# A change to a kernel

A Trainium2 kernel in raw Bass. Each change is traced through the code before it is run; then its result is given, and at the end why.

## The inputs

From the reference program:

~~~python
kernel_name = 'mk_adaln_attn_ffn_d1_seqx_r4_61bf44'
~~~

The reference program's inputs, by name, type and shape:

~~~text
x: float32 [32, 64, 256]
itok_B_0_7: int32 [32]
itok_B_0_8: int32 [32]
L0_cond_weight: float32 [8, 256, 256]
L0_cond_bias: float32 [8, 256]
L0_attn_Wq: float32 [256, 256]
L0_attn_bq: float32 [256]
L0_attn_Wk: float32 [256, 256]
L0_attn_bk: float32 [256]
L0_attn_Wv: float32 [256, 256]
L0_attn_bv: float32 [256]
L0_attn_Wo: float32 [256, 256]
L0_attn_bo: float32 [256]
L0_attn_alpha: float32 [16, 5]
L0_attn_phi: float32 [16, 5]
L0_attn_temperature: float32 [1]
L0_attn_gamma: float32 [256]
L0_attn_beta: float32 [256]
L0_cond2_W1: float32 [10, 256, 64]
L0_cond2_b1: float32 [10, 64]
L0_cond2_W2: float32 [10, 64, 256]
L0_cond2_b2: float32 [10, 256]
L0_cond2_gamma: float32 [10, 256]
L0_cond2_beta: float32 [10, 256]
L0_ffn_wf: float32 [256, 256]
L0_ffn_uf: float32 [256, 256]
L0_ffn_bf: float32 [256]
L0_ffn_wi: float32 [256, 256]
L0_ffn_ui: float32 [256, 256]
L0_ffn_bi: float32 [256]
L0_ffn_wc: float32 [256, 256]
L0_ffn_uc: float32 [256, 256]
L0_ffn_bc: float32 [256]
L0_ffn_wo: float32 [256, 256]
L0_ffn_uo: float32 [256, 256]
L0_ffn_bo: float32 [256]
L0_ffn_in_c: float32 [256]
~~~

## The kernel

This version passes the check below. Parts that the changes do not touch are left out, as marked.

~~~python
import math
from contextlib import ExitStack
import concourse.bass as bass
from concourse import mybir
P = 128
F32 = mybir.dt.float32
I32 = mybir.dt.int32
ALU = mybir.AluOpType
ACT = mybir.ActivationFunctionType
B, L, D = 32, 64, 256
KC = D // P
H, HD = 16, 16
# ... lines 13 to 30 left out
FREQS = (31.0, 37.0, 41.0, 43.0, 47.0)
NSUB, NLANG = 8, 10
EPS_LN, EPS_W = 1e-5, 1e-10
GATES = 3
WC_COLS = KC * D + KC
WA_COLS = KC * A + 2 * KC
W2_COLS = D + 1
TURN_BITS = 20
TURN = float(1 << TURN_BITS)
PI_LOW = 3.1415925
ROUND = 1.5 * 2.0 ** 23
TWO_PI_HI = 6.28125
TWO_PI_LO = 2 * math.pi - TWO_PI_HI
C_BQ, C_BK = 0, 2
C_TEMP = 4
C_ALPHA = 5
C_PHI = C_ALPHA + NP * NF
C_COLS = C_PHI + NP * NF
GCOLS = GATES * P
ON_ACT = [2, 2, 3, 3, 3, 4, 3, 4, 3, 4, 3, 4, 3, 4, 3, 4, 3, 4, 3, 4, 3, 4, 3, 4, 3, 4, 3, 4, 3, 3, 3, 2]
ACT_BEFORE = [sum(ON_ACT[:n]) for n in range(B + 1)]
SPREAD_AT = (0, (GB - SIZES[0]) // PB * PB)
SCORE_AT = [NP * L * (GB - SIZES[0])] + [0] * (NG - 1)
UCOLS = NP * L
SCORES_FIRST = [True] + [False] * (NG - 1)
# ... lines 56 to 67 stand in the diff
    return range(k * per, (k + 1) * per)
def unit_at(n):
    g = GROUP[n]
    return SCORE_AT[g] + (n - FIRST[g]) * UCOLS
def score_tiles(g, c):
    return FIRST[g] + c * SIZES[g] // 2
def tiles_for(n):
    g = GROUP[n]
    c, k = divmod(pairs_of(n)[-1], PC)
    return score_tiles(g, c) + SIZES[g] // 2 - 1 + k // 2
def last_unit_in(lo, hi, g):
    return max((m + 1 for m in range(FIRST[g]) if unit_at(m) < hi and unit_at(m) + UCOLS > lo), default=0)
def count(parts, q):
    return sum(k <= q and k % 2 == q % 2 for k in parts)
def wait(eng, sem, value):
    if value > 0:
        eng.wait_ge(sem, value)
def build(nc, x_in, xt_in, ids_in, small_in, cond_in, down_in, up_in, rows_in, wq_in, wk_in, wv_in, bv_in, wo_in,
          gate_w_in, gate_u_in, gate_b_in, c0_in, c0t_in, wout_in, uout_in, eye_in, out):
    with ExitStack() as ctx:
        def sb(name, shape, dt=F32):
            return ctx.enter_context(nc.sbuf_tensor(name, shape, dt))
        def pb(name, shape, dt=F32):
            return ctx.enter_context(nc.psum_tensor(name, shape, dt))
        def sem(name):
# ... lines 93 to 219 left out
        def _(sp):
# ... lines 221 to 251 left out
            def store(k):
                q = TAIL[k]
# ... lines 254 to 332 left out
        def _(pool):
# ... lines 334 to 338 left out
            def shifted(q):
                k = SHIFT_BY_DMA.index(q)
                if k == 0:
                    pool.wait_ge(rest_s, 16 * len(rest_consts))
                pool.wait_ge(xt_loaded[q % 2], (q // 2 + 1) * 16)
                pool.dma_start(xt[:, q % 2], rows[:, 1:2, :].to_broadcast([P, 2, D]), accum_op=ALU.add).then_inc(xt_shifted[q % 2], 16)
            def base(q):
                pool.wait_ge(rest_loaded[q % 2], (q // 2 + 1) * 32 * PB)
                pool.wait_ge(x1_ready, q + 1)
                pool.dma_start(b2[:, q % 2], x1[:, part(q)], accum_op=ALU.add).then_inc(base_moved[q % 2], 16)
            def deviation_out(q):
                pool.wait_ge(sq_ready, q + 1)
                rooted(rs[:, q % 2, :], var[:, q % 2, :], std_ready)
            def deviation_adapted(q):
                pool.wait_ge(stat_ready, q + 1)
                rooted(rs2[:, q % 2, :], mv[:, q % 2, :, 1:2].rearrange("p j o -> p (j o)"), dev_ready)
            def doubled():
                pool.wait_ge(rest_s, 16 * len(rest_consts))
                pool.tensor_scalar(state, state, 2.0, None, ALU.mult).then_inc(state_set, 1)
            links = [0]
            pool.memset(qm[:], 0.0).then_inc(setup_pool, 1)
            pool.memset(vz[:], 0.0).then_inc(setup_pool, 1)
            pool.wait_ge(setup_pool, 2)
            for u in range(2):
                pool.memset(vz[u * L:(u + 1) * L, :, :, u, HD:HV].rearrange("p b k o -> p (b k) o"), 1.0).then_inc(setup_pool, 1)
            pool.wait_ge(setup_pool, 4)
# ... lines 365 to 401 stand in the diff
            def project(dst, w, src, oc, n, sem):
                for kc in range(KC):
                    mm = pe.matmul(dst[:, 0:n], w[:, kc, oc * P:(oc + 1) * P], src[:, kc, 0:n],
                                   start=(kc == 0), stop=(kc == KC - 1))
                mm.then_inc(sem, 1)
            def turn(dst, src, nj, sem):
                for c in range(KC):
                    for j in range(nj):
                        mm = pe.transpose(dst[:, c, j * P:(j + 1) * P], src[:, j, c * P:(c + 1) * P], eye[:, :])
                mm.then_inc(sem, 1)
            def condition(q, h):
                g = GROUP[q * PB]
                j = 2 * q - FIRST[g] // 2 + h
                if j == 0:
                    pe.wait_ge(x_loaded, g * 16 + 16)
                    wait(pe, s_copied, FIRST[g])
                    wait(pe, v_ready, g)
                pe.wait_ge(wc_loaded[j], 32 * sum(SIZES[k] > 2 * j for k in range(g + 1)))
                for kc in range(KC):
                    for row, b in halves(j):
                        mm = pe.matmul(pft[row:row + L, j, :], xg[:, kc, b * L:(b + 1) * L], wc[:, b, kc * D:(kc + 1) * D],
                                       start=(kc == 0), stop=(kc == KC - 1))
                mm.then_inc(cond_done, 1)
            def turn_tokens(g):
# ... lines 426 to 439 left out
            def values(q, h):
                g = GROUP[q * PB]
                if q == 0 and h == 0:
                    pe.wait_ge(attention_s, 16 * len(attention_consts))
                    pe.wait_ge(setup_pool, 4)
                pe.wait_ge(s_copied, FIRST[g] + SIZES[g] // (1 if SCORES_FIRST[g] else 2))
                pe.wait_ge(k_ready, g * KC + KC)
                pvw = pf[:].rearrange("p c (b n) -> p (c b) n", n=P)
                for b in range(q * PB - FIRST[g] + 2 * h, q * PB - FIRST[g] + 2 * h + 2):
                    for kc in range(KC):
                        for u in range(2):
                            mm = pe.matmul(pvw[u * L:(u + 1) * L, b, :], yT[:, kc, b * L:(b + 1) * L], wv[:, kc, u, :],
                                           start=(kc == 0), stop=(kc == KC - 1))
                mm.then_inc(v_done, 1)
            def scores(m):
                g = GROUP[2 * m]
                c, h = divmod(m - FIRST[g] // 2, SIZES[g] // 4)
                if 2 * m == FIRST[g]:
                    pe.wait_ge(k_ready, g * KC + (1 if SCORES_FIRST[g] else KC))
                if c == 1 and h == 0:
                    pe.wait_ge(k_ready, g * KC + KC)
                    if not SCORES_FIRST[g]:
                        pe.wait_ge(v_ready, g + 1)
                if h == 0 and g == 0:
                    pe.wait_ge(qm_dve, c + 1)
                    pe.wait_ge(qm_act, c + 1)
                if h == 0 and g > 0:
                    pe.wait_ge(qm_loaded, ((g - 1) * KC + c + 1) * 16 * HC)
                wait(pe, s_copied, 2 * m)
                for k in range(PB):
                    b = h * PB + k
                    for u in range(2):
                        for r in range(2):
                            mm = pe.matmul(pf[u * L:(u + 1) * L, r, k * P:(k + 1) * P], kT[r * L:(r + 1) * L, c, b * L:(b + 1) * L],
                                           qm[r * L:(r + 1) * L, b + (SPREAD_AT[c] if g == 0 else 0), u, :, :], start=True, stop=True)
                mm.then_inc(s_done, 1)
            def weighted(n):
                g = GROUP[n]
                nb, fill = SIZES[g], 2 * NP // SIZES[g]
                pe.wait_ge(w_ready, n + 1)
                if n == FIRST[g]:
                    pe.wait_ge(v_ready, g + 1)
                if n % 2 == 0:
                    wait(pe, att_ready, n // 2)
                for p in pairs_of(n):
                    at = unit(n)[:, pair_in(n, p)]
                    for b in range(nb):
                        r = slice(b % 2 * L, b % 2 * L + L)
                        col = (b // 2 * fill + p % fill) * 2 * HV
                        mm = pe.matmul(pav[r, col:col + 2 * HV], at[:, b * L:(b + 1) * L], vz[:, b, p, :, :].rearrange("p u d -> p (u d)"),
                                       start=True, stop=True)
                mm.then_inc(pv_done, 1)
            def turned(q):
                g = GROUP[q * PB]
                pe.wait_ge(att_ready, FIRST[g + 1] // 2)
                if q - 2 in HELD:
# ... lines 496 to 575 left out
            def output_part(q, j):
                pe.wait_ge(z_ready, q + 1)
                if q in HELD:
                    pe.wait_ge(s_copied, B)
                    pe.wait_ge(v_ready, NG)
                home = banks[q].rearrange("p (u d) -> p u d", d=D) if q in HELD else tiles(q)
                for kc in range(KC):
                    mm = pe.matmul(home[:, j, :], zT[:, q % 2, kc, j * P:(j + 1) * P], wout[:, kc, :],
                                   start=(kc == 0 and j == 0), stop=(kc == KC - 1), skip_group_check=True)
                if j == 1:
                    mm.then_inc(go_done, 1)
# ... lines 587 to 592 left out
            def output_sum(q):
                pe.wait_ge(hoc_ready, 1)
                pe.matmul(banks[q], eye[:, :], hoc[:, :].rearrange("p (o d) -> p o d", o=1).to_broadcast([P, 2, D]),
                          start=False, stop=True, skip_group_check=True).then_inc(tail_pe, 1)
# ... lines 597 to 605 left out
            scores(0)
            queries(0, 1)
            keys(0, 1)
            scores(1)
            values(0, 0)
            values(0, 1)
            weighted(0)
            weighted(1)
            weighted(2)
            weighted(3)
# ... lines 616 to 631 left out
            output_part(0, 0)
            output_part(0, 1)
# ... lines 634 to 649 left out
            scores(2)
            scores(3)
            values(1, 0)
            values(1, 1)
            values(2, 0)
            values(2, 1)
            weighted(4)
            weighted(5)
            weighted(6)
            weighted(7)
            scores(4)
            scores(5)
            weighted(8)
            weighted(9)
            weighted(10)
            weighted(11)
# ... lines 666 to 681 left out
            output_part(1, 0)
            output_part(1, 1)
# ... lines 684 to 706 left out
            output_part(2, 0)
            output_part(2, 1)
# ... lines 709 to 724 left out
            scores(6)
            scores(7)
            values(3, 0)
            values(3, 1)
            values(4, 0)
            values(4, 1)
            weighted(12)
            weighted(13)
            weighted(14)
            weighted(15)
            scores(8)
            scores(9)
            weighted(16)
            weighted(17)
            weighted(18)
            weighted(19)
# ... lines 741 to 754 left out
            adapter_up(3)
            turn_normed(3)
            output_part(3, 0)
            output_part(3, 1)
            input_gates(12, 0)
            input_gates(12, 1)
            state_gates(12)
            state_turned(12)
            input_gates(13, 0)
            input_gates(13, 1)
            state_gates(13)
            state_turned(13)
            input_gates(14, 0)
            input_gates(14, 1)
            state_gates(14)
            state_turned(14)
            input_gates(15, 0)
            input_gates(15, 1)
            state_gates(15)
            state_turned(15)
            turned(4)
            output_projection(4, 0)
            output_projection(4, 1)
            turn_residual(4)
# ... lines 779 to 786 stand in the diff
            state_turned(16)
            input_gates(17, 0)
            input_gates(17, 1)
            state_gates(17)
            state_turned(17)
            input_gates(18, 0)
            input_gates(18, 1)
            state_gates(18)
            state_turned(18)
            input_gates(19, 0)
            input_gates(19, 1)
            state_gates(19)
            state_turned(19)
            scores(10)
            scores(11)
            values(5, 0)
            values(5, 1)
            values(6, 0)
            values(6, 1)
            weighted(20)
            weighted(21)
            weighted(22)
            weighted(23)
            scores(12)
            scores(13)
            weighted(24)
            weighted(25)
            weighted(26)
            weighted(27)
            condition(7, 0)
            condition(7, 1)
            turn_tokens(4)
            queries(4, 0)
            keys(4, 0)
            queries(4, 1)
            keys(4, 1)
            turned(5)
            output_projection(5, 0)
            output_projection(5, 1)
            turn_residual(5)
# ... lines 827 to 834 stand in the diff
            state_turned(20)
            input_gates(21, 0)
            input_gates(21, 1)
            state_gates(21)
            state_turned(21)
            input_gates(22, 0)
            input_gates(22, 1)
            state_gates(22)
            state_turned(22)
            input_gates(23, 0)
            input_gates(23, 1)
            state_gates(23)
            state_turned(23)
            turned(6)
            output_projection(6, 0)
            output_projection(6, 1)
            turn_residual(6)
# ... lines 852 to 857 stand in the diff
            input_gates(24, 1)
            state_gates(24)
            state_turned(24)
            input_gates(25, 0)
            input_gates(25, 1)
            state_gates(25)
            state_turned(25)
            input_gates(26, 0)
            input_gates(26, 1)
            state_gates(26)
            state_turned(26)
            input_gates(27, 0)
# ... lines 870 to 883 stand in the diff
            turn_residual(7)
            adapter_down(7)
            adapter_up(7)
            turn_normed(7)
            output_part(7, 0)
            output_part(7, 1)
            input_gates(28, 0)
            input_gates(28, 1)
            state_gates(28)
            state_turned(28)
            input_gates(29, 0)
            input_gates(29, 1)
            state_gates(29)
            state_turned(29)
            input_gates(30, 0)
            input_gates(30, 1)
            state_gates(30)
            state_turned(30)
            input_gates(31, 0)
            input_gates(31, 1)
# ... lines 904 to 909 stand in the diff
        def _(act):
            def tokens(q):
                g = GROUP[q * PB]
                h = 2 * q - FIRST[g] // 2
                act.wait_ge(cond_done, FIRST[g + 1] // 2)
                act.activation(ytok[:, h:h + 2, :], pft[:, h:h + 2, :], ACT.Copy).then_inc(tok_ready, 1)
            def queries(g, c):
                n = SIZES[g] * L
                if c == 0:
                    wait(act, qm_loaded, (g - 1) * KC * 16 * HC)
                    if g == 1:
                        act.wait_ge(qm_dve, KC)
                act.wait_ge(q_done, g * KC + c + 1)
                act.activation(qT[:, c, 0:n], pf[:, 0, 0:n], ACT.Identity, scale=qs[:, 0:1], bias=bqs[:, c:c + 1]).then_inc(q_ready, 1)
            def keys(g, c):
                n = SIZES[g] * L
                act.wait_ge(k_done, g * KC + c + 1)
                if g > 0:
                    act.wait_ge(s_done, score_tiles(g - 1, c + 1) // 2)
                act.activation(kT[:, c, 0:n], pf[:, 1, 0:n], ACT.Identity, bias=scal(C_BK + c)).then_inc(k_ready, 1)
            def mask_queries(c):
                act.wait_ge(q_ready, c + 1)
                if c == 1 and SPREAD_AT[1] == 0:
                    act.wait_ge(s_done, SIZES[0] // 4)
# ... lines 934 to 990 left out
            def keep_output_part(q):
                if q == 1:
                    wait(act, sum_done, len(SUMMED))
                act.wait_ge(go_done, q + 1)
                act.activation(flat(go[:, part(q)]), pr[:, q % 2, :], ACT.Copy).then_inc(go_kept, 1)
            def gate_bias(n):
                act.activation(pg[n % 2][:, 0:GCOLS], gate_b[:, :], ACT.Copy).then_inc(bias_set, 1)
            def gates(n):
                act.wait_ge(gate_done, n + 1)
                act.activation(gat[:, 0:GCOLS], pg[n % 2][:, 0:GCOLS], ACT.Tanh).then_inc(gate_ready, 1)
                if n + 2 < B:
                    act.wait_ge(gate_ready, n + 1)
                    gate_bias(n + 2)
            def tail_tanhed(k):
                q = TAIL[k]
                if q in BY_PE:
                    act.wait_ge(tail_pe, BY_PE.index(q) + 1)
                    src = banks[q].rearrange("p (u d) -> p u d", d=D)
                else:
                    act.wait_ge(tail_sum, BY_DVE.index(q) + 1)
# ... lines 1011 to 1044 left out
            angle(0, 3)
            angle(0, 4)
            sines(0, False)
            weights(0, True)
            angle(1, 3)
            angle(1, 4)
            sines(1, True)
            weights(1, True)
            angle(2, 2)
            angle(2, 3)
            angle(2, 4)
            sines(2, True)
            weights(2, True)
            angle(3, 2)
            angle(3, 3)
            angle(3, 4)
            sines(3, True)
            weights(3, True)
            tokens(1)
            tokens(2)
            queries(1, 0)
            keys(1, 0)
            queries(1, 1)
            keys(1, 1)
            turned(0)
# ... lines 1070 to 1079 stand in the diff
            gates(3)
            copy_scores(4)
            copy_scores(5)
            copy_scores(6)
            copy_scores(7)
            angle(4, 2)
            angle(4, 3)
            angle(4, 4)
            sines(4, True)
            weights(4, True)
            angle(5, 1)
            angle(5, 2)
            angle(5, 3)
            angle(5, 4)
            sines(5, True)
            weights(5, True)
            angle(6, 2)
            angle(6, 3)
            angle(6, 4)
            sines(6, True)
            weights(6, True)
            angle(7, 1)
            angle(7, 2)
            angle(7, 3)
# ... lines 1104 to 1142 left out
            keep_output_part(1)
            gates(4)
            gates(5)
            gates(6)
            gates(7)
# ... lines 1148 to 1151 left out
            keep_output_part(2)
            gates(8)
            gates(9)
            gates(10)
            gates(11)
# ... lines 1157 to 1199 left out
            angle(18, 4)
            sines(18, True)
            weights(18, True)
            angle(19, 1)
            angle(19, 2)
            angle(19, 3)
            angle(19, 4)
            sines(19, True)
            weights(19, True)
            tokens(5)
            tokens(6)
            queries(3, 0)
            keys(3, 0)
            queries(3, 1)
            keys(3, 1)
            turned(3)
            output_bias(3)
            squares(3)
            residual_turned(3)
            keep_output_part(3)
            gates(12)
            gates(13)
            gates(14)
            gates(15)
            turned(4)
# ... lines 1225 to 1231 stand in the diff
            gates(19)
            copy_scores(20)
            copy_scores(21)
            copy_scores(22)
            copy_scores(23)
            angle(20, 2)
            angle(20, 3)
            angle(20, 4)
            sines(20, True)
            weights(20, True)
            angle(21, 1)
            angle(21, 2)
            angle(21, 3)
            angle(21, 4)
            sines(21, True)
            weights(21, True)
            angle(22, 2)
            angle(22, 3)
            angle(22, 4)
            sines(22, True)
            weights(22, True)
            angle(23, 1)
            angle(23, 2)
            angle(23, 3)
            angle(23, 4)
# ... lines 1257 to 1266 left out
            weights(24, True)
            angle(25, 1)
            angle(25, 2)
            angle(25, 3)
            angle(25, 4)
            sines(25, True)
            weights(25, True)
            angle(26, 2)
            angle(26, 3)
            angle(26, 4)
            sines(26, True)
            weights(26, True)
            angle(27, 1)
            angle(27, 2)
            angle(27, 3)
            angle(27, 4)
            sines(27, True)
            weights(27, True)
            tokens(7)
            queries(4, 0)
            keys(4, 0)
            queries(4, 1)
            keys(4, 1)
            turned(5)
# ... lines 1291 to 1297 stand in the diff
            gates(23)
            turned(6)
# ... lines 1300 to 1309 stand in the diff
            angle(28, 3)
            angle(28, 4)
            sines(28, True)
            weights(28, True)
            angle(29, 2)
            angle(29, 3)
            angle(29, 4)
            sines(29, True)
            weights(29, True)
            copy_scores(30)
            copy_scores(31)
            angle(30, 2)
            angle(30, 3)
            angle(30, 4)
            sines(30, True)
            weights(30, True)
            angle(31, 3)
# ... lines 1327 to 1332 stand in the diff
            residual_turned(7)
            gates(28)
            gates(29)
            gates(30)
            gates(31)
            tail_tanhed(0)
            tail_tanhed(1)
            tail_tanhed(2)
            tail_tanhed(3)
            tail_tanhed(4)
            tail_tanhed(5)
            tail_tanhed(6)
            tail_tanhed(7)
        @block.vector
        def _(dve):
            done = [0]
            def setup(ins):
                done[0] += 1
                ins.then_inc(setup_link, 1)
                dve.wait_ge(setup_link, done[0])
            dve.wait_ge(small_s, 16)
            setup(dve.scalar_tensor_tensor(out=qs[:, 1:2], in0=scal(C_TEMP), scalar=-1.0, in1=scal(C_TEMP), op0=ALU.mult,
                                           op1=ALU.max))
            setup(dve.tensor_scalar(qs[:, 1:2], qs[:, 1:2], 0.1, None, ALU.add))
# ... lines 1357 to 1399 left out
            def values(g):
                nb = SIZES[g]
                if g == 0:
                    dve.wait_ge(setup_pool, 4)
                dve.wait_ge(v_done, FIRST[g + 1] // 2)
                wait(dve, pv_done, FIRST[g])
                vw = pf[:].rearrange("p c (b k d) -> p (c b) k d", k=NP, d=HD)
                for u in range(2):
                    r = slice(u * L, (u + 1) * L)
                    bias = bv[r, :].rearrange("p (o k d) -> p o k d", o=1, d=HD).to_broadcast([L, nb, NP, HD])
                    op = dve.tensor_tensor(vz[r, 0:nb, :, u, 0:HD], vw[r, 0:nb], bias, ALU.add)
                op.then_inc(v_ready, 1)
# ... lines 1412 to 1475 left out
            def shifted(q):
                if q == min(k for k in range(NQ) if k not in SHIFT_BY_DMA):
                    dve.wait_ge(rest_s, 16 * len(rest_consts))
                dve.wait_ge(xt_loaded[q % 2], (q // 2 + 1) * 16)
                dve.tensor_tensor(xt[:, q % 2], xt[:, q % 2], row(1), ALU.add).then_inc(xt_ready, 1)
# ... lines 1481 to 1486 left out
            def residual_added(q):
                dve.wait_ge(x1_part, q + 1)
                if q in SHIFT_BY_DMA:
                    dve.wait_ge(xt_shifted[q % 2], 16 * count(SHIFT_BY_DMA, q))
                else:
                    dve.wait_ge(xt_ready, sum(k not in SHIFT_BY_DMA for k in range(q + 1)))
# ... lines 1493 to 1501 left out
            def base(q):
                dve.wait_ge(rest_loaded[q % 2], (q // 2 + 1) * 32 * PB)
                dve.wait_ge(x1_ready, q + 1)
                dve.tensor_tensor(b2[:, q % 2], x1[:, part(q)], b2[:, q % 2], ALU.add).then_inc(base_ready, 1)
            def adapted(q):
                if q in BASE_BY_DMA:
                    dve.wait_ge(base_moved[q % 2], 16 * count(BASE_BY_DMA, q))
                else:
                    dve.wait_ge(base_ready, sum(k not in BASE_BY_DMA for k in range(q + 1)))
# ... lines 1511 to 1533 left out
            def modulated(q):
                dve.wait_ge(nt_done, q + 1)
                wait(dve, gate_done, PB * (q - 1))
                wait(dve, z_ready, q - 1)
                wait(dve, go_done, q - 1)
                z = zT[:, q % 2].rearrange("p c (b n) -> p c b n", n=L)
                dve.tensor_tensor(z, chunks(q).rearrange("p c (b n) -> p c b n", n=L), of_language(q, 0), ALU.mult).then_inc(z_part, 1)
            def shifted_language(q):
                dve.wait_ge(z_part, q + 1)
                z = zT[:, q % 2].rearrange("p c (b n) -> p c b n", n=L)
                dve.tensor_tensor(z, z, of_language(q, 1), ALU.add).then_inc(z_ready, 1)
            def cell_step(n, step):
                if step == 0:
                    dve.wait_ge(gate_ready, n + 1)
                    if n == 0:
                        dve.wait_ge(state_set, 1)
                    else:
                        dve.wait_ge(c_ready, n)
                    dve.scalar_tensor_tensor(out=fc[:].rearrange("p k n -> p (k n)"), in0=gat[:, 0:2 * P], scalar=1.0, in1=gat[:, 2 * P:4 * P],
                                             op0=ALU.add, op1=ALU.mult).then_inc(cell, 1)
                else:
                    dve.wait_ge(cell, n + 1)
                    dve.scalar_tensor_tensor(out=state, in0=fc[:, 1, :], scalar=0.5, in1=fc[:, 0, :],
                                             op0=ALU.mult, op1=ALU.add).then_inc(c_ready, 1)
            def state_copy(n):
                dve.wait_ge(ct_done, n + 1)
                dve.tensor_scalar(cT[:].rearrange("p c n -> p (c n)"), pct[:, :], 0.5, None, ALU.mult).then_inc(ct_ready, 1)
# ... lines 1561 to 1563 left out
            def tail_added(q):
                dve.wait_ge(go_kept, q + 1)
                dve.wait_ge(hoc_ready, 1)
                dve.tensor_tensor(go[:, part(q)], go[:, part(q)], hoc[:, :].rearrange("p (o d) -> p o d", o=1).to_broadcast([P, 2, D]),
                                  ALU.add).then_inc(tail_sum, 1)
            def tail_residual(k):
                q = TAIL[k]
# ... lines 1571 to 1576 left out
            values(0)
# ... lines 1578 to 1591 left out
            add_sine(1, 1)
            add_sine(1, 2)
            add_sine(1, 3)
            add_sine(1, 4)
            divided(0, 0)
            divided(0, 1)
            divided(0, 2)
            angle(2, 0)
            angle(2, 1)
            wrap(2)
            add_sine(2, 0)
            add_sine(2, 1)
            add_sine(2, 2)
            add_sine(2, 3)
            add_sine(2, 4)
            angle(3, 0)
            angle(3, 1)
            wrap(3)
            add_sine(3, 0)
            add_sine(3, 1)
            add_sine(3, 2)
            add_sine(3, 3)
            add_sine(3, 4)
            divided(1, 0)
            divided(1, 1)
# ... lines 1617 to 1624 stand in the diff
            moments(0, 0)
            moments(0, 1)
            normalise(0)
            modulated(0)
            shifted_language(0)
            cell_step(0, 0)
            cell_step(0, 1)
            state_copy(0)
            cell_step(1, 0)
            cell_step(1, 1)
            state_copy(1)
            cell_step(2, 0)
            cell_step(2, 1)
            state_copy(2)
            cell_step(3, 0)
            cell_step(3, 1)
            state_copy(3)
            values(1)
            angle(4, 0)
            angle(4, 1)
            wrap(4)
            add_sine(4, 0)
            add_sine(4, 1)
            add_sine(4, 2)
            add_sine(4, 3)
# ... lines 1650 to 1687 left out
            wrap(9)
            add_sine(9, 0)
            add_sine(9, 1)
            add_sine(9, 2)
            add_sine(9, 3)
            add_sine(9, 4)
            divided(4, 0)
            divided(4, 1)
            divided(4, 2)
            angle(10, 0)
            angle(10, 1)
            wrap(10)
            add_sine(10, 0)
            add_sine(10, 1)
            add_sine(10, 2)
            add_sine(10, 3)
            add_sine(10, 4)
            angle(11, 0)
            wrap(11)
            add_sine(11, 0)
            add_sine(11, 1)
            add_sine(11, 2)
            add_sine(11, 3)
            add_sine(11, 4)
            divided(5, 0)
# ... lines 1713 to 1720 stand in the diff
            moments(1, 0)
            moments(1, 1)
            normalise(1)
            modulated(1)
            shifted_language(1)
            cell_step(4, 0)
            cell_step(4, 1)
            state_copy(4)
            cell_step(5, 0)
            cell_step(5, 1)
            state_copy(5)
            cell_step(6, 0)
            cell_step(6, 1)
            state_copy(6)
# ... lines 1735 to 1742 stand in the diff
            moments(2, 0)
            moments(2, 1)
            normalise(2)
            modulated(2)
            shifted_language(2)
            cell_step(8, 0)
            cell_step(8, 1)
            state_copy(8)
            cell_step(9, 0)
            cell_step(9, 1)
            state_copy(9)
            cell_step(10, 0)
            cell_step(10, 1)
            state_copy(10)
            cell_step(11, 0)
            cell_step(11, 1)
            state_copy(11)
            values(2)
            angle(12, 0)
            angle(12, 1)
            wrap(12)
            add_sine(12, 0)
            add_sine(12, 1)
            add_sine(12, 2)
# ... lines 1767 to 1806 left out
            add_sine(17, 0)
            add_sine(17, 1)
            add_sine(17, 2)
            add_sine(17, 3)
            add_sine(17, 4)
            divided(8, 0)
            divided(8, 1)
            divided(8, 2)
            angle(18, 0)
            angle(18, 1)
            wrap(18)
            add_sine(18, 0)
            add_sine(18, 1)
            add_sine(18, 2)
            add_sine(18, 3)
            add_sine(18, 4)
            angle(19, 0)
            wrap(19)
            add_sine(19, 0)
            add_sine(19, 1)
            add_sine(19, 2)
            add_sine(19, 3)
            add_sine(19, 4)
            divided(9, 0)
# ... lines 1831 to 1838 stand in the diff
            moments(3, 0)
            moments(3, 1)
            normalise(3)
            modulated(3)
            shifted_language(3)
            cell_step(12, 0)
            cell_step(12, 1)
            state_copy(12)
            cell_step(13, 0)
            cell_step(13, 1)
            state_copy(13)
            cell_step(14, 0)
            cell_step(14, 1)
            state_copy(14)
# ... lines 1853 to 1860 stand in the diff
            moments(4, 0)
            moments(4, 1)
            normalise(4)
            modulated(4)
            shifted_language(4)
            cell_step(16, 0)
            cell_step(16, 1)
            state_copy(16)
            cell_step(17, 0)
            cell_step(17, 1)
            state_copy(17)
            cell_step(18, 0)
            cell_step(18, 1)
            state_copy(18)
            cell_step(19, 0)
            cell_step(19, 1)
            state_copy(19)
            values(3)
            angle(20, 0)
            angle(20, 1)
            wrap(20)
            add_sine(20, 0)
            add_sine(20, 1)
            add_sine(20, 2)
# ... lines 1885 to 1924 left out
            add_sine(25, 0)
            add_sine(25, 1)
            add_sine(25, 2)
            add_sine(25, 3)
            add_sine(25, 4)
            divided(12, 0)
            divided(12, 1)
            divided(12, 2)
            angle(26, 0)
            angle(26, 1)
            wrap(26)
            add_sine(26, 0)
            add_sine(26, 1)
            add_sine(26, 2)
            add_sine(26, 3)
            add_sine(26, 4)
            angle(27, 0)
            wrap(27)
            add_sine(27, 0)
            add_sine(27, 1)
            add_sine(27, 2)
            add_sine(27, 3)
            add_sine(27, 4)
            divided(13, 0)
# ... lines 1949 to 1956 stand in the diff
            moments(5, 0)
            moments(5, 1)
            normalise(5)
            modulated(5)
            shifted_language(5)
            cell_step(20, 0)
            cell_step(20, 1)
            state_copy(20)
            cell_step(21, 0)
            cell_step(21, 1)
            state_copy(21)
            cell_step(22, 0)
            cell_step(22, 1)
            state_copy(22)
# ... lines 1971 to 1998 stand in the diff
            wrap(28)
            add_sine(28, 0)
            add_sine(28, 1)
            add_sine(28, 2)
            add_sine(28, 3)
            add_sine(28, 4)
            angle(29, 0)
            angle(29, 1)
            wrap(29)
            add_sine(29, 0)
            add_sine(29, 1)
            add_sine(29, 2)
            add_sine(29, 3)
            add_sine(29, 4)
            divided(14, 0)
            divided(14, 1)
            divided(14, 2)
            angle(30, 0)
            angle(30, 1)
            wrap(30)
            add_sine(30, 0)
            add_sine(30, 1)
            add_sine(30, 2)
            add_sine(30, 3)
            add_sine(30, 4)
            angle(31, 0)
            angle(31, 1)
            angle(31, 2)
            wrap(31)
            add_sine(31, 0)
            add_sine(31, 1)
            add_sine(31, 2)
            add_sine(31, 3)
            add_sine(31, 4)
# ... lines 2033 to 2040 stand in the diff
            moments(7, 0)
            moments(7, 1)
            normalise(7)
            modulated(7)
            shifted_language(7)
            cell_step(28, 0)
            cell_step(28, 1)
            state_copy(28)
            cell_step(29, 0)
            cell_step(29, 1)
            state_copy(29)
            cell_step(30, 0)
            cell_step(30, 1)
            state_copy(30)
            cell_step(31, 0)
            cell_step(31, 1)
            state_copy(31)
            state_output()
            tail_added(0)
# ... lines 2060 to 2067 stand in the diff
            tail_residual(3)
            tail_residual(4)
            tail_residual(5)
            tail_residual(6)
            tail_residual(7)
_OUT = (B * L // P, P, D)
def kernel(**inputs):
    import numpy as np
    import concourse.bacc as bacc
    from concourse.bass_utils import run_bass_kernel_spmd
    a = {k: np.asarray(v) for k, v in inputs.items()}
    def chunked(w):
        o, i = w.shape
        return w.T.reshape(i // P, P, o).transpose(1, 0, 2)
    def cols(v):
        return v.reshape(KC, P).T
    x = a["x"].reshape(B * L, KC, P).transpose(2, 1, 0)
    xt = a["x"].reshape(B * L // P, P, D)
    rows_of = np.stack([np.broadcast_to(a[n], (P, D)) for n in ("L0_attn_gamma", "L0_attn_beta", "L0_ffn_bo", "L0_attn_bo")], axis=1)
    ids = np.concatenate([a["itok_B_0_7"], a["itok_B_0_8"]]).reshape(1, 2 * B)
    rows = a["L0_attn_temperature"]
    def by_pair(v):
        v = v.reshape(NP, 2, NF).transpose(1, 0, 2).reshape(2, 1, NP * NF)
        return np.broadcast_to(v, (2, L, NP * NF)).reshape(P, NP * NF)
    small = np.concatenate([cols(a["L0_attn_bq"]), cols(a["L0_attn_bk"]), np.broadcast_to(rows, (P, rows.size)),
# ... lines 2093 to 2127 left out
~~~

## The check

Each version is built for the chip and then run in the instruction-level simulator with its race detector on. The run must end, and the outputs must be finite and agree with the reference within bounds. A version can fail by a data race, a semaphore race, a deadlock, NaN or inf, wrong values, a read of memory that it has not written, or a refusal by the build. The simulator fills memory that was never written with NaN and refuses most reads of bytes that still belong to an earlier tile.

## Change 1, to the kernel above

~~~diff
--- before.py
+++ after.py
@@ -56,12 +56,12 @@
 SUMMED = ()
 SUM_PAIRS = ()
 LATE = 32
-SHIFT_BY_DMA = (0, 1, 2, 3, 4, 5, 6, 7)
-BASE_BY_DMA = (0, 1, 2, 3, 4, 5, 6, 7)
-HELD = ()
-BY_PE = (6, 7)
-BY_DVE = (0, 1, 2, 3, 4, 5)
-TAIL = (0, 1, 2, 3, 4, 5, 6, 7)
+SHIFT_BY_DMA = ()
+BASE_BY_DMA = ()
+HELD = (4, 5)
+BY_PE = (4, 5, 6, 7)
+BY_DVE = (0, 1, 2, 3)
+TAIL = (0, 4, 1, 5, 2, 6, 3, 7)
 def pairs_of(n):
     per = NP // SIZES[GROUP[n]]
     k = n - FIRST[GROUP[n]]
@@ -365,37 +365,21 @@
             pool.memset(mhalf[:, :], -0.5).then_inc(setup_pool, 1)
             pool.wait_ge(setup_pool, 5)
             deviation_out(0)
-            shifted(0)
-            base(0)
             deviation_adapted(0)
             doubled()
             deviation_out(1)
-            shifted(1)
-            base(1)
             deviation_adapted(1)
             deviation_out(2)
-            shifted(2)
-            base(2)
             deviation_adapted(2)
             deviation_out(3)
-            shifted(3)
-            base(3)
             deviation_adapted(3)
             deviation_out(4)
-            shifted(4)
-            base(4)
             deviation_adapted(4)
             deviation_out(5)
-            shifted(5)
-            base(5)
             deviation_adapted(5)
             deviation_out(6)
-            shifted(6)
-            base(6)
             deviation_adapted(6)
             deviation_out(7)
-            shifted(7)
-            base(7)
             deviation_adapted(7)
         @block.tensor
         def _(pe):
@@ -779,8 +763,6 @@
             adapter_down(4)
             adapter_up(4)
             turn_normed(4)
-            output_part(4, 0)
-            output_part(4, 1)
             input_gates(16, 0)
             input_gates(16, 1)
             state_gates(16)
@@ -827,8 +809,6 @@
             adapter_down(5)
             adapter_up(5)
             turn_normed(5)
-            output_part(5, 0)
-            output_part(5, 1)
             input_gates(20, 0)
             input_gates(20, 1)
             state_gates(20)
@@ -852,6 +832,18 @@
             adapter_down(6)
             adapter_up(6)
             turn_normed(6)
+            scores(14)
+            values(7, 0)
+            values(7, 1)
+            weighted(28)
+            weighted(29)
+            scores(15)
+            weighted(30)
+            weighted(31)
+            output_part(4, 0)
+            output_part(4, 1)
+            output_part(5, 0)
+            output_part(5, 1)
             output_part(6, 0)
             output_part(6, 1)
             input_gates(24, 0)
@@ -870,14 +862,6 @@
             input_gates(27, 1)
             state_gates(27)
             state_turned(27)
-            scores(14)
-            values(7, 0)
-            values(7, 1)
-            weighted(28)
-            weighted(29)
-            scores(15)
-            weighted(30)
-            weighted(31)
             turned(7)
             output_projection(7, 0)
             output_projection(7, 1)
@@ -904,6 +888,8 @@
             state_gates(31)
             state_turned(31)
             state_output()
+            output_sum(4)
+            output_sum(5)
             output_sum(6)
             output_sum(7)
         @block.scalar
@@ -1070,10 +1056,10 @@
             output_bias(0)
             squares(0)
             residual_turned(0)
+            keep_output_part(0)
             first_biases()
             halved(0)
             halved(1)
-            keep_output_part(0)
             gates(0)
             gates(1)
             gates(2)
@@ -1225,7 +1211,6 @@
             output_bias(4)
             squares(4)
             residual_turned(4)
-            keep_output_part(4)
             gates(16)
             gates(17)
             gates(18)
@@ -1291,7 +1276,6 @@
             output_bias(5)
             squares(5)
             residual_turned(5)
-            keep_output_part(5)
             gates(20)
             gates(21)
             gates(22)
@@ -1300,10 +1284,6 @@
             output_bias(6)
             squares(6)
             residual_turned(6)
-            gates(24)
-            gates(25)
-            gates(26)
-            gates(27)
             copy_scores(28)
             copy_scores(29)
             angle(28, 2)
@@ -1327,6 +1307,10 @@
             angle(31, 4)
             sines(31, True)
             weights(31, True)
+            gates(24)
+            gates(25)
+            gates(26)
+            gates(27)
             turned(7)
             output_bias(7)
             squares(7)
@@ -1617,8 +1601,10 @@
             divided(1, 2)
             conditioned(1)
             centre_output_row()
+            shifted(0)
             residual(0)
             residual_added(0)
+            base(0)
             hidden(0, 0)
             hidden(0, 1)
             adapted(0)
@@ -1713,8 +1699,10 @@
             divided(5, 1)
             divided(5, 2)
             conditioned(2)
+            shifted(1)
             residual(1)
             residual_added(1)
+            base(1)
             hidden(1, 0)
             hidden(1, 1)
             adapted(1)
@@ -1735,8 +1723,10 @@
             cell_step(7, 0)
             cell_step(7, 1)
             state_copy(7)
+            shifted(2)
             residual(2)
             residual_added(2)
+            base(2)
             hidden(2, 0)
             hidden(2, 1)
             adapted(2)
@@ -1831,8 +1821,10 @@
             divided(9, 1)
             divided(9, 2)
             conditioned(3)
+            shifted(3)
             residual(3)
             residual_added(3)
+            base(3)
             hidden(3, 0)
             hidden(3, 1)
             adapted(3)
@@ -1853,8 +1845,10 @@
             cell_step(15, 0)
             cell_step(15, 1)
             state_copy(15)
+            shifted(4)
             residual(4)
             residual_added(4)
+            base(4)
             hidden(4, 0)
             hidden(4, 1)
             adapted(4)
@@ -1949,8 +1943,10 @@
             divided(13, 1)
             divided(13, 2)
             conditioned(4)
+            shifted(5)
             residual(5)
             residual_added(5)
+            base(5)
             hidden(5, 0)
             hidden(5, 1)
             adapted(5)
@@ -1971,28 +1967,16 @@
             cell_step(23, 0)
             cell_step(23, 1)
             state_copy(23)
+            shifted(6)
             residual(6)
             residual_added(6)
+            base(6)
             hidden(6, 0)
             hidden(6, 1)
             adapted(6)
             moments(6, 0)
             moments(6, 1)
             normalise(6)
-            modulated(6)
-            shifted_language(6)
-            cell_step(24, 0)
-            cell_step(24, 1)
-            state_copy(24)
-            cell_step(25, 0)
-            cell_step(25, 1)
-            state_copy(25)
-            cell_step(26, 0)
-            cell_step(26, 1)
-            state_copy(26)
-            cell_step(27, 0)
-            cell_step(27, 1)
-            state_copy(27)
             values(4)
             angle(28, 0)
             angle(28, 1)
@@ -2033,8 +2017,24 @@
             divided(15, 0)
             divided(15, 1)
             divided(15, 2)
+            modulated(6)
+            shifted_language(6)
+            cell_step(24, 0)
+            cell_step(24, 1)
+            state_copy(24)
+            cell_step(25, 0)
+            cell_step(25, 1)
+            state_copy(25)
+            cell_step(26, 0)
+            cell_step(26, 1)
+            state_copy(26)
+            cell_step(27, 0)
+            cell_step(27, 1)
+            state_copy(27)
+            shifted(7)
             residual(7)
             residual_added(7)
+            base(7)
             hidden(7, 0)
             hidden(7, 1)
             adapted(7)
@@ -2060,8 +2060,6 @@
             tail_added(1)
             tail_added(2)
             tail_added(3)
-            tail_added(4)
-            tail_added(5)
             tail_residual(0)
             tail_residual(1)
             tail_residual(2)
~~~

### Trace

**Step 1. Hunks in order.**
- Constants: `SHIFT_BY_DMA` and `BASE_BY_DMA` become empty. `HELD = (4, 5)`, `BY_PE = (4, 5, 6, 7)`, `BY_DVE = (0, 1, 2, 3)`, and `TAIL` is interleaved.
- Pool: eight `shifted` and eight `base` calls go (xt, b2, `xt_shifted`, `base_moved`).
- PE: `output_part(4)` and `output_part(5)` move behind `weighted(31)`. The block scores(14) to weighted(31) moves ahead of `output_part(6)`. `output_sum(4)` and `output_sum(5)` are added.
- ACT: `keep_output_part(0)` moves ahead of `first_biases()`. `keep_output_part(4)` and `(5)` go. gates(24..27) move behind `weights(31)`.
- DVE: `shifted(q)` and `base(q)` are added for q = 0..7. `modulated(6)` to `state_copy(27)` move behind `divided(15, 2)`. `tail_added(4)` and `(5)` go.

**Step 2. Does the xt shift on DVE have its waits?**
With the empty tuple, `min(k for k in range(NQ) if k not in SHIFT_BY_DMA)` is 0, so `shifted(0)` waits `rest_s`. Every call waits `xt_loaded[q % 2]` at (q // 2 + 1) * 16: 16 for q=0, 32 for q=3, 64 for q=7. The add is in place in SBUF and increments `xt_ready`. `residual_added(q)` takes its else branch and waits `xt_ready` at q + 1, namely 1, 4 and 8 for the same calls. Only these eight calls increment it, in DVE order. The Trainium skill warns that consecutive DVE instructions do not make a read-after-write safe, and this semaphore wait supplies the order. SP's condition for reloading xt is left out, and it cannot be traced here.

**Step 3. Does the base add have the same cover?**
`base(q)` waits `rest_loaded` and `x1_ready` at q + 1, then adds x1 into b2 and increments `base_ready`. `adapted(q)` takes the else branch and waits `base_ready` at q + 1. For q=0 that is 1, and for q=7 it is 8. On DVE, `base(q)` stands after `residual_added(q)` and before `adapted(q)`, so no wait points forward within the queue. The increment of `x1_ready` is in lines left out, but Pool's removed `base` used the same threshold. Pool's other user of `rest_s`, `doubled()`, waits for it itself, so losing `shifted(0)` on Pool drops no wait that `doubled` needed.

**Step 4. Can `keep_output_part(0)` deadlock in its earlier place?**
It waits `go_done >= 1`, from `output_part(0, 1)`. That needs `z_ready >= 1`, hence `modulated(0)` and `shifted_language(0)` on DVE. These stand before `cell_step(0, 0)`, the first DVE step that waits on a gate. On PE, `output_part(0, ...)` stands before 16 unprinted lines. For four tokens, `input_gates` twice, `state_gates` and `state_turned` make 16, so the gates come after it, as they do for q=3. The ACT calls delayed are `first_biases` and `halved`; the printed chain to `z_ready` 1 contains neither. Their bodies are left out. No printed cycle results.

**Step 5. Is zT overwritten before the postponed `output_part` reads it?**
`output_part(4)` reads `zT[:, 0]` and `output_part(5)` reads `zT[:, 1]`, now late.
- `modulated(5)` writes slot 1. It waits `go_done >= 4`, met by output parts 0..3, which precede on PE. That slot's previous output part was part 3.
- `modulated(6)` writes slot 0. It waits `go_done >= 5`, so part 4 has completed. It also waits `gate_done >= 20`, so the input gates of tokens 16..19 have finished.
- `modulated(7)` writes slot 1. It waits `go_done >= 6`, so part 5 has completed, and `gate_done >= 24`.

The increments come from PE in the order 0..7, so each threshold identifies the part meant.

**Step 6. Do the new waits around part 4 form a cycle?**
`output_part(4)` waits `z_ready >= 5`, `s_copied >= 32` and `v_ready >= NG`.
- NG is 5, because group 4 is the last in `values(4)`. DVE runs `values(4)` before `modulated(6)`, and it needs `v_done` 16 from PE `values(7, 1)`, which stands ahead of `output_part(4)`.
- `s_copied` 32 comes from `copy_scores(31)`, which follows `scores(15)` and stands before gates(24) on ACT.
- `weighted(30)` waits `att_ready >= 15`, from `divided(14)`, which DVE runs before `modulated(6)`. `weighted(31)` needs `weights(31)` and its sines, also ahead of both moved blocks.

Then part 4 gives `go_done` 5, `modulated(6)` and `shifted_language(6)` give `z_ready` 7, `output_part(6)` proceeds, input_gates(24) follows, and ACT reaches gates(24) after `weights(31)`. The biases for 24 and 25 were written by `gates(22)` and `gates(23)`. The old DVE order would have blocked here: `modulated(6)` ahead of `values(4)` would wait for part 4, which waits for `v_ready` 5. Its relocation removes that cycle.

**Step 7. What does PE meet inside the moved block?**
`scores(14)` is m=14 with FIRST=28, c=0, and waits `s_copied >= 28`. `values(7, 0)` waits `s_copied >= 28 + 2`, and ACT runs `copy_scores(28)` and `(29)` directly after `residual_turned(6)`. `scores(15)` is c=1 and waits `v_ready >= 5`, from `values(4)`. That DVE call follows `normalise(6)` and needs nothing later from PE. `turn_normed(6)` needs `normalise(6)` only. The queues advance.

**Step 8. Are the held banks free for parts 4 and 5, and do they stay untouched?**
The definition of `banks` is left out. The two HELD waits, `s_copied` B and `v_ready` NG, are the ones that release pf, so pf's two banks are the likely home. All printed pf writers (among them scores, values; queries and keys by their readers) precede on PE, and ACT and DVE reads are covered by those waits. After part 5 the printed PE list contains no scores, values, queries, keys or condition call. If pf is the home, the partial sums survive until `output_sum`. Homes of the adapter tiles and `state_output` are not printed.

**Step 9. Does accumulation with `start=False` work there?**
In `output_part`, only kc=0, j=0 has `start=True`. A [P, 2, D] fp32 region is 512 words, one bank. The skill's PSUM page says the first matmul clears the whole bank's bits, so j=1, kc=0 overwrites and kc=1 adds. All 512 columns then have their bits set, and `output_sum(4)` adds the hoc row by identity. This uses the zero-region rule properly, with a single open group in each bank.

**Step 10. What about pr after parts 4 and 5 leave it?**
`turned(6)` and `turned(7)` enter the `if q - 2 in HELD` branch, whose body is left out. `go_kept` now stops at 4, so a wait for 5 or 6 there would hang, but the branch exists for exactly this case. `turned(6)` stands behind input_gates(16..23), needing the z values that consumed chunks(4). For q=6, `turn_normed(6)` stays in its tile longer. The inserted block writes the pf tiles and pav, and `output_part(6)` writes only after `z_ready >= 7`, when `modulated(6)` has read it.

**Step 11. Do the tail indices match?**
`output_sum` runs 4, 5, 6, 7, so `tail_pe` 1..4 equals `BY_PE.index(q) + 1`. `tail_added` runs 0..3, with `go_kept >= q + 1` at most 4, matching the four keeps; `tail_sum` 1..4 matches `BY_DVE`. `tail_tanhed(1)` takes q=4 and waits `tail_pe` 1; `output_sum(5)` is in another bank meanwhile if `banks` gives each q its own. `store(k)` and `tail_residual(k)` both take `q = TAIL[k]`, so the permutation stays consistent.

**Step 12. Weighing.**
No printed line gives a race or a cycle. The riskiest new access is part 4's write to its held bank, closed by `pe.wait_ge(s_copied, B)` and `pe.wait_ge(v_ready, NG)`; the zT reuse is closed by `wait(dve, go_done, q - 1)`. The remaining risk is in unprinted lines: `banks`, the HELD branch in `turned`, and SP's reload waits. The forecast is a pass.

Verdict before the run: it passes the check (chance of passing: 84 in 100).

### Result

The version passed the check.

## Why change 1 passed

A near version deadlocked:

~~~text
DeadlockException: Deadlock detected!
simulate(): machine quiescent with 25 timeline(s) still parked — deadlock:
  core 0 I-1301: parked on SemWait { wait: SyncWait { sync_type: semaphore, id: 149, ant_name: Some("sq_ready"), wait_mode: sem_ge_imm, wait_value: Some(6), wait_reg: None }, receive_overhead_ns: 35 }
  core 0 I-2418: parked on SemWait { wait: SyncWait { sync_type: semaphore, id: 132, ant_name: Some("s_copied"), wait_mode: sem_ge_imm, wait_value: Some(32), wait_reg: None }, receive_overhead_ns: 12 }
[cut]
~~~

From that version to this one (the hunks that bear on the fault; one other is left out):

~~~diff
--- before.py
+++ after.py
@@ -764,6 +764,4 @@
             adapter_up(4)
             turn_normed(4)
-            output_part(4, 0)
-            output_part(4, 1)
             input_gates(16, 0)
             input_gates(16, 1)
@@ -812,6 +810,4 @@
             adapter_up(5)
             turn_normed(5)
-            output_part(5, 0)
-            output_part(5, 1)
             input_gates(20, 0)
             input_gates(20, 1)
@@ -837,4 +833,16 @@
             adapter_up(6)
             turn_normed(6)
+            scores(14)
+            values(7, 0)
+            values(7, 1)
+            weighted(28)
+            weighted(29)
+            scores(15)
+            weighted(30)
+            weighted(31)
+            output_part(4, 0)
+            output_part(4, 1)
+            output_part(5, 0)
+            output_part(5, 1)
             output_part(6, 0)
             output_part(6, 1)
@@ -855,12 +863,4 @@
             state_gates(27)
             state_turned(27)
-            scores(14)
-            values(7, 0)
-            values(7, 1)
-            weighted(28)
-            weighted(29)
-            scores(15)
-            weighted(30)
-            weighted(31)
             turned(7)
             output_projection(7, 0)
@@ -1285,8 +1285,4 @@
             squares(6)
             residual_turned(6)
-            gates(24)
-            gates(25)
-            gates(26)
-            gates(27)
             copy_scores(28)
             copy_scores(29)
@@ -1312,4 +1308,8 @@
             sines(31, True)
             weights(31, True)
+            gates(24)
+            gates(25)
+            gates(26)
+            gates(27)
             turned(7)
             output_bias(7)
@@ -1978,18 +1978,4 @@
             moments(6, 1)
             normalise(6)
-            modulated(6)
-            shifted_language(6)
-            cell_step(24, 0)
-            cell_step(24, 1)
-            state_copy(24)
-            cell_step(25, 0)
-            cell_step(25, 1)
-            state_copy(25)
-            cell_step(26, 0)
-            cell_step(26, 1)
-            state_copy(26)
-            cell_step(27, 0)
-            cell_step(27, 1)
-            state_copy(27)
             values(4)
             angle(28, 0)
@@ -2032,4 +2018,18 @@
             divided(15, 1)
             divided(15, 2)
+            modulated(6)
+            shifted_language(6)
+            cell_step(24, 0)
+            cell_step(24, 1)
+            state_copy(24)
+            cell_step(25, 0)
+            cell_step(25, 1)
+            state_copy(25)
+            cell_step(26, 0)
+            cell_step(26, 1)
+            state_copy(26)
+            cell_step(27, 0)
+            cell_step(27, 1)
+            state_copy(27)
             shifted(7)
             residual(7)
~~~

It holds because every engine's order now agrees with the waits of the held parts. `HELD = (4, 5)` makes `output_part(4, 0)` wait `pe.wait_ge(s_copied, B)`, which is 32, and `pe.wait_ge(v_ready, NG)`.

In the near version that call stood right after `turn_normed(4)` on PE, ahead of every block still needed to reach 32: `scores(10)` to `scores(15)` come later on the same PE queue, so `copy_scores(20)` to `copy_scores(31)` can never run. PE blocks itself. The message shows I-2418 parked on `s_copied` with `wait_value: Some(32)`. I-1301, parked on `sq_ready` at 6, fits Pool's `deviation_out(5)`, whose `pool.wait_ge(sq_ready, q + 1)` is 6; likely it follows from PE never reaching `turned(5)`.

This version issues scores(14) through weighted(31) first, then parts 4 and 5. The other queues had to follow. On DVE `values(4)` and the divided calls precede `modulated(6)`, whose `wait(dve, go_done, q - 1)` needs part 4. On ACT `copy_scores(28)` to `weights(31, True)` precede `gates(24)`, whose gate matmuls come after those parts on PE.

The rule, that a queue cannot pass a wait fed by its own later work, comes from the code and the message.

The trace in hindsight. The forecast was right. Step 6 decided it: it followed `s_copied` 32 and `v_ready` 5 through PE, ACT and DVE, and found that `modulated(6)` ahead of `values(4)` would close a cycle.

One step is loosely worded. Step 10 says `turned(6)` stands "behind input_gates(16..23), needing the z values that consumed chunks(4)". The printed order behind those gates is right, but z for tokens 16..23 is written by `modulated(4)` and `modulated(5)`, so it consumed chunks of both 4 and 5.

Step 8 guessed that pf is the home of `banks`; step 10 rested on the left-out branch in `turned`, step 2 on SP's left-out reload. The pass shows that none of these breaks the simulator's run, though not where `banks` lies; the chip is not run.

To carry over. When a matmul group gains a wait for the final count of an earlier phase, check that everything producing that count stands before it on its own queue, and that no other queue puts a consumer of that group ahead of a producer.
